# A change to a kernel

A Trainium2 kernel in raw Bass. Each change is traced through the code before it is run; then its result is given, and at the end why.

## The inputs

From the reference program:

~~~python
kernel_name = 'mk_seq_postln_d1_jaxref_r4_21fde0'
_drawn_inputs = setup_inputs
def setup_inputs(seed: int=0):
    np.random.seed(seed)
    _w = jnp.asarray
    def _L0_attn_setup():
        import jax, jax.numpy as jnp
        import numpy as np
        D_MODEL = 512
        NUM_HEADS = 16
        HEAD_DIM = D_MODEL // NUM_HEADS
        def _rotary(x, head_dim):
            T = x.shape[-2]
            pos = jnp.arange(T, dtype=jnp.float32)[:, None]
            dim = jnp.arange(head_dim // 2, dtype=jnp.float32)[None, :]
            angle = pos * (1.0 / jnp.power(10000.0, 2.0 * dim / head_dim))
            cos = jnp.cos(angle)
            sin = jnp.sin(angle)
            x1 = x[..., :head_dim // 2]
            x2 = x[..., head_dim // 2:]
            return jnp.concatenate([x1 * cos - x2 * sin, x2 * cos + x1 * sin], axis=-1)
        key = jax.random.key(seed)
        ks = jax.random.split(key, 9)
        B, T, D, H, HD = (2, 512, D_MODEL, NUM_HEADS, HEAD_DIM)
        s = 1.0 / np.sqrt(D)
        return {'x': jax.random.normal(ks[0], (B, T, D), jnp.float32), 'Wq': jax.random.normal(ks[1], (D, D), jnp.float32) * s, 'bq': jnp.zeros((D,), jnp.float32), 'Wk': jax.random.normal(ks[2], (D, HD), jnp.float32) * s, 'bk': jnp.zeros((HD,), jnp.float32), 'Wv': jax.random.normal(ks[3], (D, HD), jnp.float32) * s, 'bv': jnp.zeros((HD,), jnp.float32), 'Wo': jax.random.normal(ks[4], (D, D), jnp.float32) * s, 'bo': jnp.zeros((D,), jnp.float32)}
    _L0_attn_in = _L0_attn_setup()
    def _L0_ffn_setup():
        import jax, jax.numpy as jnp
        import numpy as np
        EPS = 1e-08
        def _quantize(w):
            gamma = jnp.mean(jnp.abs(w))
            return jnp.clip(jnp.round(w / (gamma + EPS)), -1.0, 1.0)
        def _bitlinear(x, w):
            return jnp.matmul(x, _quantize(w).T)
        key = jax.random.key(seed)
        k1, k2, k3, k4 = jax.random.split(key, 4)
        d, h = (512, 1408)
        x = jax.random.normal(k1, (4, 512, d), dtype=jnp.float32)
        w1 = jax.random.normal(k2, (h, d), dtype=jnp.float32)
        w2 = jax.random.normal(k3, (h, d), dtype=jnp.float32)
        w3 = jax.random.normal(k4, (d, h), dtype=jnp.float32)
        return {'x': x, 'w1': w1, 'w2': w2, 'w3': w3}
    _L0_ffn_in = _L0_ffn_setup()
    _d = {'L0_attn_x': _L0_attn_in['x'], 'L0_attn_Wq': _L0_attn_in['Wq'], 'L0_attn_bq': _L0_attn_in['bq'], 'L0_attn_Wk': _L0_attn_in['Wk'], 'L0_attn_bk': _L0_attn_in['bk'], 'L0_attn_Wv': _L0_attn_in['Wv'], 'L0_attn_bv': _L0_attn_in['bv'], 'L0_attn_Wo': _L0_attn_in['Wo'], 'L0_attn_bo': _L0_attn_in['bo'], 'L0_ffn_w1': _L0_ffn_in['w1'], 'L0_ffn_w2': _L0_ffn_in['w2'], 'L0_ffn_w3': _L0_ffn_in['w3']}
    _x0 = _d['L0_attn_x']
    _d['L0_attn_x'] = jax.random.normal(jax.random.fold_in(jax.random.key(seed), 1), (4, 512, 512), dtype=_x0.dtype)
    del _x0
    return _d
def setup_inputs(seed=0):
    import zlib
    import numpy as np
    out = dict(_drawn_inputs(seed))
    spreads = {'L0_attn_bq': (0.0, 0.553),
     'L0_attn_bk': (0.0, 0.764),
     'L0_attn_bv': (0.0, 0.1),
     'L0_attn_bo': (0.0, 0.1)}
    factors = {}
    for name, (base, spread) in spreads.items():
        noise = np.random.default_rng([zlib.crc32(name.encode()), seed]).standard_normal(out[name].shape)
        drawn = base * np.exp(spread * noise) if base else spread * noise
        out[name] = jnp.asarray(drawn.astype(out[name].dtype))
    for name, factor in factors.items():
        out[name] = (out[name] * factor).astype(out[name].dtype)
    return out
~~~

## The kernel

This version passes the check below. Parts that the changes do not touch are left out, as marked.

~~~python
from contextlib import ExitStack
import numpy as np
import concourse.bass as bass
from concourse import mybir
F32 = mybir.dt.float32
F32R = mybir.dt.float32r
F16 = mybir.dt.float16
ALU = mybir.AluOpType
ACT = mybir.ActivationFunctionType
AX = mybir.AxisListType
RADD = bass.bass_isa.ReduceOp.add
P = 128
B, T, D, H, F = 4, 512, 512, 16, 1408
HD = D // H
DT = D // P
TT = T // P
HG = H * HD // P
HPG = H // HG
FT = F // P
SCALE = float(HD) ** -0.5
LN_EPS = 1e-5
Q_EPS = 1e-8
H_SCALE = 32.0
G_SCALE = 2 * H_SCALE
PTR = HPG
QR = 2
PIECES = 4
SR = 3
UNITS = ["q0", "k", "q1", "q2", "q3"]
BESIDE = (["up0", "up1", "up2", "up3", "q2", "up4", "up5", "up6", "q3"]
          + [f"up{f}" for f in range(7, FT)] + ["", "dn0", "dn1"])
BESIDE += [""] * (H + 1 - len(BESIDE))
ABS_AT = [0, 2, 10]
QUANTISE_AT = list(range(1, 9)) + list(range(11, 15))
def bank_uses(bank):
    uses = ["q0", "q1", "ht0", "ht2"] if bank == "a" else ["k", "vp", "ht1", "vf", "ht3"]
    for h in range(H + 1):
        if h % HPG == 1 and h > HPG and bank == "a":
            uses.append(f"r{h // HPG - 1}")
        use = BESIDE[h]
        if use[:2] == "up" or (use[:1] == "q" and bank == "a"):
            uses.append(use)
        elif use[:2] == "dn" and (int(use[2:]) % 2 == 0) == (bank == "a"):
            uses.append(use)
    uses += ["dn2", f"r{HG - 1}", "wo0", "wo2"] if bank == "a" else ["dn3", "wo1", "wo3"]
    return uses
def at_use(bank, period, use):
    uses = bank_uses(bank)
    early = [u for u in uses if u[:2] not in ("ht", "up", "dn")]
    if isinstance(period, int) and period == 0:
        return early.index(use) + 1
    if isinstance(period, int) and period == B:
        late = [u for u in uses if u[:2] in ("ht", "up", "dn")]
        return len(early) + (B - 1) * len(uses) + late.index(use) + 1
    return len(early) + (period - 1) * len(uses) + uses.index(use) + 1
def layer(nc, xT, x, wq, small, wo, b_rows, w1, w2, w3, table, out):
    with ExitStack() as ctx:
        def sb(name, shape, dt=F32):
            return ctx.enter_context(nc.sbuf_tensor(name, shape, dt))
        def sem(name):
            return ctx.enter_context(nc.semaphore(name))
# ... lines 62 to 65 left out
        q1 = sb("q1", [P, DT * F], F16)
        q2 = sb("q2", [P, DT * F], F16)
        q3 = sb("q3", [P, FT * D], F16)
# ... lines 69 to 86 left out
        rT = sb("rT", [P, T])
        cx = sb("cx", [P, HG, T])
        stat = sb("stat", [P, 2, TT, 6])
        mv = sb("mv", [P, 2, TT, 2])
        rstd = sb("rstd", [P, 2, TT])
        nhalf = sb("nhalf", [P, 1])
        asum = sb("asum", [P, 3])
        atot = sb("atot", [P, 3])
        thr = sb("thr", [P, 3, 2])
        gT = late[:, 0:FT * T].bitcast(F16).rearrange("p (s f t) -> p s f t", s=2, f=FT)
        hT = late[:, FT * T:FT * T + DT * T].bitcast(F16).rearrange("p (s k t) -> p s k t", s=2, k=DT)
        h_sb = late[:, FT * T + DT * T:FT * T + 2 * DT * T].rearrange("p (t d) -> p t d", t=TT)
        xb = late[:, FT * T + 2 * DT * T:FT * T + 3 * DT * T].rearrange("p (t d) -> p t d", t=TT)
        wk_ld = small_sb[:, 0:DT * HD].rearrange("p (k d) -> p k d", k=DT)
# ... lines 101 to 106 left out
        stage = [late[:, n * DT * F:(n + 1) * DT * F] for n in (0, 1, 0)]
# ... lines 108 to 110 left out
        def bank(name):
            return ctx.enter_context(nc.psum_tensor(name, [P, 512], F32))
# ... lines 113 to 122 left out
        w_ffn = [sem(f"w_ffn{n}") for n in range(3)]
        abs_summed = sem("abs_summed")
        abs_total = sem("abs_total")
        thr_step = sem("thr_step")
        compared = sem("compared")
# ... lines 128 to 142 left out
        hi_done = sem("hi_done")
        lo_done = sem("lo_done")
# ... lines 145 to 168 left out
        def stand(engine):
            engine.sem_inc(stood, 1)
        def ain(b, use):
            return at_use("a", b, use)
        def bin_(b, use):
            return at_use("b", b, use)
        def wide(n):
            return (a_ps, a_filled, a_drained, ain) if n % 2 == 0 else (b_ps, b_filled, b_drained, bin_)
        def gated_tile(b, f):
            return raw[:, f % 2, :] if isinstance(b, int) else b_ps[:, :]
        def piece(ap, c):
            return ap[:, c * DT * F // PIECES:(c + 1) * DT * F // PIECES]
        block = ctx.enter_context(nc.Block())
        @block.sync
        def _(sp):
            sp.dma_start(wq_sb[:, :, :], wq.rearrange("(k p) n -> p k n", p=P)).then_inc(wq_in, 16)
            def stack(b, g):
                sp.wait_ge(lo_done, b * len(UNITS) + UNITS.index(f"q{g}") + 1)
                for j in range(HPG):
                    for r in range(4):
                        half = (hi, lo)[r % 2]
                        sp.dma_start(q_st[HD * r:HD * (r + 1), g % QR * HPG + j, :].bitcast(F32),
                                     half[HD * j:HD * (j + 1), :].bitcast(F32)).then_inc(q_in[j], 16)
            def period(b):
                first = isinstance(b, int)
                sp.dma_start(xT_sb[:, :, :].rearrange("p k t -> p (k t)"), xT[b, :, :]).then_inc(xT_in, 16)
                if first:
                    sp.wait_ge(xT_in, 16)
                    sp.dma_start(stage[0], w1).then_inc(w_ffn[0], 16)
                    sp.dma_start(wo_sb[:, :, :], wo.rearrange("(k p) n -> p k n", p=P)).then_inc(wo_in, 16)
                    sp.dma_start(stage[1], w2).then_inc(w_ffn[1], 16)
                stack(b, 0)
                stack(b, 1)
                if not first:
                    sp.wait_ge(normed, (b * 2 - 1) * TT)
                    stand(sp)
                    sp.dma_start(xb, x[b, :, :].rearrange("(t p) d -> p t d", p=P)).then_inc(x_in, 16)
                sp.wait_ge(scored, (b * H + HPG) * TT)
                stand(sp)
                stack(b, 2)
                if first:
                    sp.wait_ge(quantised, PIECES)
                    sp.dma_start(stage[2], w3).then_inc(w_ffn[2], 16)
                sp.wait_ge(scored, (b * H + 2 * HPG) * TT)
                stand(sp)
                stack(b, 3)
                if first:
                    sp.wait_ge(quantised, 2 * PIECES)
                    sp.dma_start(xb, x[b, :, :].rearrange("(t p) d -> p t d", p=P)).then_inc(x_in, 16)
                sp.wait_ge(a_filled, ain(b, "q3"))
                stand(sp)
            period(0)
            with sp.Fori(1, B) as b:
                period(b)
        @block.gpsimd
        def _(pool):
            pool.memset(nhalf[:, :], -0.5).then_inc(nhalf_set, 1)
            pool.wait_ge(nhalf_set, 1)
            def cosines(b, name):
                u = UNITS.index(name)
                if name == "k":
                    pool.wait_ge(b_drained, bin_(b, "k"))
                else:
                    pool.wait_ge(a_drained, ain(b, name))
                pool.wait_ge(rotated, b * len(UNITS) + u)
                pool.tensor_tensor(rot[:, 0, :], raw[:, u % 2, :], cos_sb, ALU.mult).then_inc(cos_done, 1)
            def total(n):
                pool.wait_ge(abs_summed, n + 1)
                pool.partition_all_reduce(atot[:, n:n + 1], asum[:, n:n + 1], P, RADD).then_inc(abs_total, 1)
            def rstds(c, ln):
                for t in range(TT):
                    n = (c * 2 + ln) * TT + t
                    pool.wait_ge(mv_done, n + 1)
                    stand(pool)
                    pool.tensor_scalar(rstd[:, ln, t:t + 1], mv[:, ln, t, 1:2], LN_EPS, None,
                                       ALU.add).then_inc(eps_added, 1)
                    pool.wait_ge(eps_added, n + 1)
                    pool.tensor_tensor(rstd[:, ln, t:t + 1], rstd[:, ln, t:t + 1], nhalf[:, :],
                                       ALU.pow).then_inc(rstd_done, 1)
            def store(c):
                for t in range(TT):
                    pool.wait_ge(normed, (c * 2 + 1) * TT + t + 1)
                    stand(pool)
                    pool.dma_start(out[c, t * P:(t + 1) * P, :], h_sb[:, t, :]).then_inc(stored, 16)
            def period(b):
                first = isinstance(b, int)
                cosines(b, "q0")
                cosines(b, "k")
                cosines(b, "q1")
                if first:
                    total(0)
                    total(1)
                cosines(b, "q2")
                cosines(b, "q3")
                if first:
                    total(2)
                pool.wait_ge(x_in, (b + 1) * 16)
                for t in range(TT):
                    pool.tensor_tensor(xb[:, t, :], xb[:, t, :], bo_sb, ALU.add).then_inc(bo_added, 1)
                if not first:
                    rstds(b - 1, 1)
                    store(b - 1)
                rstds(b, 0)
            pool.wait_ge(table_in, 16)
            pool.wait_ge(b_in, 16)
            period(0)
            with pool.Fori(1, B) as b:
                period(b)
            rstds(B - 1, 1)
            store(B - 1)
            pool.wait_ge(stored, B * TT * 16)
        @block.scalar
        def _(act):
            act.dma_start(small_sb[:, :], small).then_inc(small_in, 16)
            act.dma_start(table_sb[:, :], table).then_inc(table_in, 16)
            act.dma_start(b_sb[:, :], b_rows.partition_broadcast(P)).then_inc(b_in, 16)
            def unit(b, name):
                u = UNITS.index(name)
                seen = b * len(UNITS) + max(u - 1, 0)
                act.wait_ge(cos_done, seen)
                act.wait_ge(swapped, seen)
                if name == "k":
                    act.wait_ge(b_filled, bin_(b, name))
                    act.activation(raw[:, u % 2, :], b_ps[:, :], ACT.Identity,
                                   bias=bias[:, HG:HG + 1]).then_inc(b_drained, 1)
                else:
                    g = int(name[1:])
                    act.wait_ge(a_filled, ain(b, name))
                    act.activation(raw[:, u % 2, :], a_ps[:, :], ACT.Identity, bias=bias[:, g:g + 1],
                                   scale=-SCALE).then_inc(a_drained, 1)
            def h_high(b, t):
                ps, filled, drained, at = wide(t)
                act.wait_ge(filled, at(b, f"ht{t}"))
                act.activation(hT[:, 0, :, t * P:(t + 1) * P], ps[:, :].rearrange("p (k t) -> p k t", k=DT),
                               ACT.Copy, scale=H_SCALE).then_inc(h_hi, 1)
            def tanh(b, f):
                act.wait_ge(a_filled, ain(b, f"up{f}"))
                if f and isinstance(b, int):
                    act.wait_ge(b_drained, bin_(b, f"up{f - 1}"))
                elif f:
                    act.wait_ge(gated, (b - 1) * FT + f)
                act.activation(th[:, :], a_ps[:, :], ACT.Tanh, scale=0.5 / H_SCALE).then_inc(a_drained, 1)
            def g_high(b, f):
                if isinstance(b, int):
                    act.wait_ge(b_drained, bin_(b, f"up{f}"))
                else:
                    act.wait_ge(gated, (b - 1) * FT + f + 1)
                act.activation(gT[:, 0, f, :], gated_tile(b, f), ACT.Copy).then_inc(g_hi, 1)
            def exps(b, h, t):
                n = h * TT + t
                act.wait_ge(maxed, b * H * TT + n + 1)
                if t == 0:
                    act.wait_ge(transposed, b * H * TT + max(h - 1, 0) * TT)
                act.activation(p_sb[:, h % 2, t, :], s_ps[n % SR][:, :], ACT.Exp,
                               bias=sh_sb[:, n % (2 * SR):n % (2 * SR) + 1], scale=-1.0,
                               accum_out=sums[:, h, t:t + 1]).then_inc(expd, 1)
            def move(b, h, k):
                act.wait_ge(transposed, b * H * TT + h * TT + k + 1)
                if h >= PTR:
                    act.wait_ge(ctx_filled, b * HG + (h - PTR) // HPG + 1)
                act.activation(pt_sb[:, h % PTR, k, :], t_ps[k % 2][:, :], ACT.Copy).then_inc(pt_act, 1)
            def norm_row(b, g):
                act.wait_ge(a_filled, ain(b, f"r{g}"))
                act.wait_ge(ctx_done, b * HG + g)
                act.activation(rT[:, :], a_ps[:, :], ACT.Copy).then_inc(a_drained, 1)
            def period(b):
                first = isinstance(b, int)
                unit(b, "q0")
                unit(b, "k")
                act.wait_ge(b_filled, bin_(b, "vp"))
                act.activation(vp_sb, b_ps[:, :], ACT.Copy).then_inc(b_drained, 1)
                unit(b, "q1")
                if not first:
                    for t in range(TT):
                        h_high(b, t)
                owed = ""
                for h in range(H + 1):
                    use = BESIDE[h]
                    if first and use[:1] != "q":
                        use = ""
                    if owed:
                        g_high(b, int(owed[2:]))
                    if h < H:
                        exps(b, h, 0)
                        exps(b, h, 1)
                    owed = use if use[:2] == "up" else ""
                    if h % HPG == 1 and h > HPG:
                        norm_row(b, h // HPG - 1)
                    if h < H:
                        exps(b, h, 2)
                    if use[:2] == "up":
                        tanh(b, int(use[2:]))
                    if use[:1] == "q":
                        unit(b, use)
                    if h >= 1:
                        move(b, h - 1, 0)
                    if h < H:
                        exps(b, h, 3)
                    if h >= 1:
                        move(b, h - 1, 2)
                    if first and h in ABS_AT:
                        n = ABS_AT.index(h)
                        act.wait_ge(w_ffn[n], 16)
                        act.activation((q1, q2, q3)[n][:, :], stage[n], ACT.Abs,
                                       accum_out=asum[:, n:n + 1]).then_inc(abs_summed, 1)
                norm_row(b, HG - 1)
            act.wait_ge(bias_scaled, 1)
            period(0)
            with act.Fori(1, B) as b:
                period(b)
            for t in range(TT):
# ... lines 380 to 383 left out
        @block.vector
        def _(dve):
            dve.wait_ge(small_in, 16)
            dve.tensor_scalar(bias[:, 0:HG], bias[:, 0:HG], -SCALE, None, ALU.mult).then_inc(bias_scaled, 1)
            dve.tensor_copy(wk_sb[:, :, :, :], wk_ld.unsqueeze(2).broadcast_to([P, DT, HPG, HD])
                            ).then_inc(wk_repeated, 1)
            def thresholds(n):
                dve.wait_ge(abs_total, n + 1)
                dve.tensor_scalar(thr[:, n, 0:1], atot[:, n:n + 1], 1.0 / (D * F), Q_EPS, ALU.mult,
                                  ALU.add).then_inc(thr_step, 1)
                dve.wait_ge(thr_step, 3 * n + 1)
                dve.tensor_scalar(thr[:, n, 1:2], thr[:, n, 0:1], -0.5, None, ALU.mult).then_inc(thr_step, 1)
                dve.wait_ge(thr_step, 3 * n + 2)
                dve.tensor_scalar(thr[:, n, 0:1], thr[:, n, 0:1], 0.5, None, ALU.mult).then_inc(thr_step, 1)
                dve.wait_ge(thr_step, 3 * n + 3)
            def quantise(n, c):
                q, w = piece((q1, q2, q3)[n], c), piece(stage[n], c)
                dve.tensor_scalar(q, w, thr[:, n, 1:2], None, ALU.is_lt).then_inc(compared, 1)
                dve.wait_ge(compared, n * PIECES + c + 1)
                dve.scalar_tensor_tensor(out=q, in0=w, scalar=thr[:, n, 0:1], in1=q, op0=ALU.is_gt,
                                         op1=ALU.subtract).then_inc(quantised, 1)
            def unit(b, name):
                u = UNITS.index(name)
                n = b * len(UNITS) + u
                if name == "k":
                    dve.wait_ge(b_drained, bin_(b, "k"))
                else:
                    dve.wait_ge(a_drained, ain(b, name))
                dve.wait_ge(lo_done, n)
                stand(dve)
                dve.stream_shuffle(rot[:, 1, :], raw[:, u % 2, :],
                                   [(i + HD // 2) % HD for i in range(HD)]).then_inc(swapped, 1)
                dve.wait_ge(swapped, n + 1)
                dve.tensor_tensor(rot[:, 1, :], rot[:, 1, :], sin_sb, ALU.mult).then_inc(sin_done, 1)
                dve.wait_ge(sin_done, n + 1)
                dve.wait_ge(cos_done, n + 1)
                dve.tensor_tensor(rot[:, 1, :], rot[:, 0, :], rot[:, 1, :], ALU.add).then_inc(rotated, 1)
                dve.wait_ge(rotated, n + 1)
                if name == "k":
                    dve.tensor_copy(k_st[0:64, :], rot[0:64, 1, :]).then_inc(k_ready, 1)
                    dve.tensor_copy(k_st[64:128, :], rot[64:128, 1, :]).then_inc(hi_done, 1)
                    dve.wait_ge(hi_done, n + 1)
                    dve.tensor_tensor(k_st[64:128, :], rot[64:128, 1, :], k_st[64:128, :].bitcast(F32),
                                      ALU.subtract).then_inc(lo_done, 1)
                else:
                    g = int(name[1:])
                    for j in range(HPG):
                        dve.wait_ge(q_in[j], (b * HG + g) * 16 * 4)
                    dve.tensor_copy(hi[:, :], rot[:, 1, :]).then_inc(hi_done, 1)
                    dve.wait_ge(hi_done, n + 1)
                    dve.tensor_tensor(lo[:, :], rot[:, 1, :], hi[:, :].bitcast(F32),
                                      ALU.subtract).then_inc(lo_done, 1)
            def h_low(b, t):
                ps, filled, drained, at = wide(t)
                dve.wait_ge(h_hi, (b - 1) * TT + t + 1)
                dve.scalar_tensor_tensor(out=hT[:, 1, :, t * P:(t + 1) * P],
                                         in0=ps[:, :].rearrange("p (k t) -> p k t", k=DT), scalar=H_SCALE,
                                         in1=hT[:, 0, :, t * P:(t + 1) * P], op0=ALU.mult,
                                         op1=ALU.subtract).then_inc(drained, 1)
            def gate(b, f):
                dve.wait_ge(b_filled, bin_(b, f"up{f}"))
                dve.wait_ge(a_drained, ain(b, f"up{f}"))
                if isinstance(b, int):
                    if f >= 2:
                        dve.wait_ge(g_low_done, f - 1)
                    dve.scalar_tensor_tensor(out=raw[:, f % 2, :], in0=th[:, :], scalar=1.0, in1=b_ps[:, :],
                                             op0=ALU.add, op1=ALU.mult).then_inc(b_drained, 1)
                else:
                    dve.scalar_tensor_tensor(out=b_ps[:, :], in0=th[:, :], scalar=1.0, in1=b_ps[:, :],
                                             op0=ALU.add, op1=ALU.mult).then_inc(gated, 1)
            def g_low(b, f):
                dve.wait_ge(g_hi, (b - 1) * FT + f + 1)
                dve.tensor_tensor(gT[:, 1, f, :], gated_tile(b, f), gT[:, 0, f, :], ALU.subtract
                                  ).then_inc(g_low_done if isinstance(b, int) else b_drained, 1)
            def stats(c, ln, t, src):
                n = (c * 2 + ln) * TT + t
                dve.bn_stats(stat[:, ln, t, :], src[:, t, :]).then_inc(stat_done, 1)
                dve.wait_ge(stat_done, n + 1)
                stand(dve)
                dve.bn_aggr(mv[:, ln, t, :], stat[:, ln, t, :]).then_inc(mv_done, 1)
            def norm(c, ln, t, src):
                dve.wait_ge(rstd_done, (c * 2 + ln) * TT + t + 1)
                dve.tensor_scalar(h_sb[:, t, :], src[:, t, :], mv[:, ln, t, 0:1], rstd[:, ln, t:t + 1],
                                  ALU.subtract, ALU.mult).then_inc(normed, 1)
            def ffn_out(b, t):
                ps, filled, drained, at = wide(t)
                dve.wait_ge(filled, at(b, f"dn{t}"))
                dve.scalar_tensor_tensor(out=h_sb[:, t, :], in0=ps[:, :], scalar=1.0 / G_SCALE, in1=h_sb[:, t, :],
                                         op0=ALU.mult, op1=ALU.add).then_inc(drained, 1)
                dve.wait_ge(drained, at(b, f"dn{t}"))
                stats(b - 1, 1, t, h_sb)
            def row_max(b, h, t):
                n = h * TT + t
                dve.wait_ge(scored, b * H * TT + n + 1)
                dve.tensor_reduce(sh_sb[:, n % (2 * SR):n % (2 * SR) + 1], s_ps[n % SR][:, :], AX.X,
                                  ALU.min).then_inc(maxed, 1)
            def move(b, h, k):
                dve.wait_ge(transposed, b * H * TT + h * TT + k + 1)
                if h >= PTR:
                    dve.wait_ge(ctx_filled, b * HG + (h - PTR) // HPG + 1)
                dve.tensor_copy(pt_sb[:, h % PTR, k, :], t_ps[k % 2][:, :]).then_inc(pt_dve, 1)
            def reciprocals(b, g):
                dve.wait_ge(expd, b * H * TT + (g + 1) * HPG * TT)
                hs = slice(g * HPG, (g + 1) * HPG)
                dve.wait_ge(rexp_done, b * HG + g)
                dve.reciprocal(rc[:, hs, :], sums[:, hs, :]).then_inc(recip_done, 1)
                dve.wait_ge(recip_done, b * HG + g + 1)
                dve.tensor_copy(rexp[:, :, :, :], rc[:, hs, :].rearrange("p j t -> p t j").unsqueeze(3)
                                .broadcast_to([P, TT, HPG, HD])).then_inc(rexp_done, 1)
            def normalise(b, g):
                dve.wait_ge(ctx_filled, b * HG + g + 1)
                dve.wait_ge(a_drained, ain(b, f"r{g}"))
                dve.tensor_tensor(cx[:, g, :], c_ps[:, :], rT[:, :], ALU.mult).then_inc(ctx_done, 1)
            def period(b):
                first = isinstance(b, int)
                if first:
                    dve.wait_ge(table_in, 16)
                unit(b, "q0")
                unit(b, "k")
                if first:
                    dve.wait_ge(b_in, 16)
                else:
                    h_low(b, 0)
                    h_low(b, 1)
                dve.wait_ge(b_filled, bin_(b, "vf"))
                dve.tensor_tensor(v_sb[:, :, :], b_ps[:, 0:TT * HD].rearrange("p (t d) -> p t d", t=TT),
                                  bv_sb.unsqueeze(1).broadcast_to([P, TT, HD]), ALU.add
                                  ).then_inc(b_drained, 1)
                if not first:
                    h_low(b, 2)
                    h_low(b, 3)
                unit(b, "q1")
                owed = ""
                for h in range(H + 1):
                    use = BESIDE[h]
                    if first and use[:1] != "q":
                        use = ""
                    if h < H:
                        row_max(b, h, 0)
                    if owed:
                        g_low(b, int(owed[2:]))
                    if h < H:
                        row_max(b, h, 1)
                        row_max(b, h, 2)
                    if h % HPG == 0 and h:
                        reciprocals(b, h // HPG - 1)
                    owed = use if use[:2] == "up" else ""
                    if h >= 1:
                        move(b, h - 1, 1)
                    if h % HPG == 1 and h > HPG:
                        normalise(b, h // HPG - 1)
                    if h < H:
                        row_max(b, h, 3)
                    if use[:2] == "up":
                        gate(b, int(use[2:]))
                    if h >= 1:
                        move(b, h - 1, 3)
                    if use[:1] == "q":
                        unit(b, use)
                    if use[:2] == "dn":
                        ffn_out(b, int(use[2:]))
                    if first and h in QUANTISE_AT:
                        n, c = divmod(QUANTISE_AT.index(h), PIECES)
                        if c == 0:
                            thresholds(n)
                        quantise(n, c)
                if not first:
                    norm(b - 1, 1, 0, h_sb)
                    norm(b - 1, 1, 1, h_sb)
                    ffn_out(b, 2)
                normalise(b, HG - 1)
                if not first:
                    ffn_out(b, 3)
                    norm(b - 1, 1, 2, h_sb)
                    norm(b - 1, 1, 3, h_sb)
                dve.wait_ge(normed, b * 2 * TT)
                for t in range(TT):
                    ps, filled, drained, at = wide(t)
                    dve.wait_ge(bo_added, b * TT + t + 1)
                    dve.wait_ge(filled, at(b, f"wo{t}"))
                    dve.tensor_tensor(xb[:, t, :], ps[:, :], xb[:, t, :], ALU.add).then_inc(drained, 1)
                    dve.wait_ge(drained, at(b, f"wo{t}"))
                    stats(b, 0, t, xb)
                    if t == 1:
# ... lines 568 to 585 left out
        def _(pe):
            pe.wait_ge(wq_in, 16)
            def project_q(b, g):
                pe.wait_ge(a_drained, ain(b, f"q{g}") - 1)
                for k in range(DT):
                    mm = pe.matmul(a_ps[:, :], wq_sb[:, k, g * P:(g + 1) * P], xT_sb[:, k, :],
                                   start=(k == 0), stop=(k == DT - 1))
                mm.then_inc(a_filled, 1)
            def turn_h(b, t):
                ps, filled, drained, at = wide(t)
                pe.wait_ge(normed, (b - 1) * 2 * TT + t + 1)
                pe.wait_ge(drained, at(b, f"ht{t}") - 1)
                for k in range(DT):
                    mm = pe.transpose(ps[:, k * P:(k + 1) * P], h_sb[:, t, k * P:(k + 1) * P], id_sb)
                mm.then_inc(filled, 1)
            def up(b, f, half):
                ps, filled, drained, at = wide(half)
                w = (q1v, q2v)[half]
                if f == 0 and half == 0:
                    pe.wait_ge(b_drained, bin_(b, "ht3"))
                pe.wait_ge(drained, at(b, f"up{f}") - 1)
                for k in range(DT):
                    for s in range(2):
                        mm = pe.matmul(ps[:, :], w[:, k, f * P:(f + 1) * P], hT[:, s, k, :],
                                       start=(k == 0 and s == 0), stop=(k == DT - 1 and s == 1))
                mm.then_inc(filled, 1)
            def down(b, t):
                ps, filled, drained, at = wide(t)
                pe.wait_ge(drained, at(b, f"dn{t}") - 1)
                for f in range(FT):
                    if t == 0 and isinstance(b, int):
                        pe.wait_ge(g_low_done, f + 1)
                    elif t == 0:
                        pe.wait_ge(b_drained, bin_(b, f"up{f}"))
                    for s in range(2):
                        mm = pe.matmul(ps[:, :], gT[:, s, f, t * P:(t + 1) * P], q3v[:, f, :],
                                       start=(f == 0 and s == 0), stop=(f == FT - 1 and s == 1))
                mm.then_inc(filled, 1)
            def score(b, h, t):
                n = h * TT + t
                pe.wait_ge(expd, b * H * TT + max(n - SR + 1, 0))
                if t == 0:
                    pe.wait_ge(q_in[h % HPG], (b * HG + h // HPG + 1) * 16 * 4)
                if n == 0:
                    pe.wait_ge(lo_done, b * len(UNITS) + UNITS.index("k") + 1)
                pe.matmul(s_ps[n % SR][:, :], q_st[:, h % (QR * HPG), t * P:(t + 1) * P], k_st[:, :],
                          start=True, stop=True).then_inc(scored, 1)
            def turn(b, h, k):
                pe.wait_ge(expd, b * H * TT + (h + 1) * TT)
                if k % 2 == 0:
                    pe.wait_ge(pt_act, b * H * 2 + h * 2 + k // 2)
                else:
                    pe.wait_ge(pt_dve, b * H * 2 + h * 2 + k // 2)
                for t in range(TT):
                    mm = pe.transpose(t_ps[k % 2][:, t * P:(t + 1) * P], p_sb[:, h % 2, t, k * P:(k + 1) * P],
                                      id_sb)
                mm.then_inc(transposed, 1)
            def context(b, g):
                pe.wait_ge(rexp_done, b * HG + g + 1)
                pe.wait_ge(a_drained, ain(b, f"r{g}") - 1)
                for t in range(TT):
                    mm = pe.transpose(a_ps[:, t * P:(t + 1) * P], rexp[:, t, :, :].rearrange("p j d -> p (j d)"),
                                      id_sb)
                mm.then_inc(a_filled, 1)
                pe.wait_ge(ctx_done, b * HG + g)
                pe.wait_ge(pt_act, b * H * 2 + (g + 1) * HPG * 2)
                pe.wait_ge(pt_dve, b * H * 2 + (g + 1) * HPG * 2)
                for k in range(TT):
                    for j in range(HPG):
                        mm = pe.matmul(c_ps[HD * j:HD * (j + 1), :], v_sb[:, k, :],
                                       pt_sb[:, (g * HPG + j) % PTR, k, :], start=(k == 0), stop=(k == TT - 1))
                mm.then_inc(ctx_filled, 1)
            def period(b):
# ... lines 659 to 680 left out
                for t in range(TT):
                    mm = pe.matmul(b_ps[:, t * HD:(t + 1) * HD], vp_sb[:, t * P:(t + 1) * P], eye4_sb,
                                   start=True, stop=True)
                mm.then_inc(b_filled, 1)
                if not first:
                    turn_h(b, 2)
                    turn_h(b, 3)
                for h in range(H + 1):
# ... lines 689 to 703 left out
                        turn(b, h - 1, 1)
                    if h < H:
                        score(b, h, 3)
                    if use[:2] == "up":
                        up(b, int(use[2:]), 1)
                    if use[:2] == "dn":
                        down(b, int(use[2:]))
                    if h >= 1:
                        turn(b, h - 1, 2)
                        turn(b, h - 1, 3)
                if not first:
                    down(b, 2)
                context(b, HG - 1)
                if not first:
                    down(b, 3)
                if first:
                    pe.wait_ge(wo_in, 16)
                for t in range(TT):
                    ps, filled, drained, at = wide(t)
                    pe.wait_ge(drained, at(b, f"wo{t}") - 1)
                    for g in range(HG):
                        if t == 0:
                            pe.wait_ge(ctx_done, b * HG + g + 1)
                        mm = pe.matmul(ps[:, :], cx[:, g, t * P:(t + 1) * P], wo_sb[:, g, :],
                                       start=(g == 0), stop=(g == HG - 1))
                    mm.then_inc(filled, 1)
            period(0)
            pe.wait_ge(quantised, 3 * PIECES)
            with pe.Fori(1, B) as b:
                period(b)
# ... lines 734 to 740 left out
def table():
    f32 = np.float32
    pairs = np.arange(HD // 2, dtype=f32)
    step = (f32(1) / np.power(f32(10000), f32(2) * pairs / f32(HD))).astype(f32)
    angle = (np.arange(T, dtype=f32)[:, None] * step[None, :]).T
    cos, sin = np.cos(angle).astype(f32), np.sin(angle).astype(f32)
    return np.concatenate([np.tile(np.concatenate([cos, cos]), (HPG, 1)),
                           np.tile(np.concatenate([-sin, sin]), (HPG, 1)),
                           np.eye(P, dtype=f32), np.tile(np.eye(HD, dtype=f32), (HPG, 1))], axis=1)
def kernel(L0_attn_x, L0_attn_Wq, L0_attn_bq, L0_attn_Wk, L0_attn_bk, L0_attn_Wv, L0_attn_bv, L0_attn_Wo,
# ... lines 751 to 753 left out
    def rows(a, tiles):
        return np.ascontiguousarray(a.reshape(tiles, P, -1).transpose(1, 0, 2).reshape(P, -1))
    x = np.asarray(L0_attn_x)
    arrays = {
# ... lines 758 to 760 left out
        "small": np.concatenate([rows(np.asarray(L0_attn_Wk), DT), rows(np.asarray(L0_attn_Wv), DT),
                                 np.asarray(L0_attn_bq).reshape(HG, P).T,
                                 np.tile(np.asarray(L0_attn_bk), HPG).reshape(P, 1)], axis=1),
# ... lines 764 to 771 left out
    aps = [nc.dram_tensor(f"in_{n}", a.shape, mybir.dt.from_np(a.dtype), kind="ExternalInput").ap()
           for n, a in arrays.items()]
    out = nc.dram_tensor("out", (B, T, D), F32, kind="ExternalOutput").ap()
# ... lines 775 to 778 left out
~~~

## The check

Each version is built for the chip and then run in the instruction-level simulator with its race detector on. The run must end, and the outputs must be finite and agree with the reference within bounds. A version can fail by a data race, a semaphore race, a deadlock, NaN or inf, wrong values, a read of memory that it has not written, or a refusal by the build. The simulator fills memory that was never written with NaN and refuses most reads of bytes that still belong to an earlier tile.

## Change 1, to the kernel above

~~~diff
--- before.py
+++ after.py
@@ -28,10 +28,10 @@
 SR = 3
 UNITS = ["q0", "k", "q1", "q2", "q3"]
 BESIDE = (["up0", "up1", "up2", "up3", "q2", "up4", "up5", "up6", "q3"]
-          + [f"up{f}" for f in range(7, FT)] + ["", "dn0", "dn1"])
-BESIDE += [""] * (H + 1 - len(BESIDE))
-ABS_AT = [0, 2, 10]
-QUANTISE_AT = list(range(1, 9)) + list(range(11, 15))
+          + [f"up{f}" for f in range(7, FT)] + ["dn0", "dn1", "dn2", "dn3"])
+DOWN_CUT = 7
+ABS_AT = [0, 0, 1, 1, 2, 3, 4, 5, 9, 9, 10, 10]
+QUANTISE_AT = [2, 3, 4, 5, 6, 7, 8, 9, 11, 12, 13, 14]
 def bank_uses(bank):
     uses = ["q0", "q1", "ht0", "ht2"] if bank == "a" else ["k", "vp", "ht1", "vf", "ht3"]
     for h in range(H + 1):
@@ -42,7 +42,7 @@
             uses.append(use)
         elif use[:2] == "dn" and (int(use[2:]) % 2 == 0) == (bank == "a"):
             uses.append(use)
-    uses += ["dn2", f"r{HG - 1}", "wo0", "wo2"] if bank == "a" else ["dn3", "wo1", "wo3"]
+    uses += [f"r{HG - 1}", "wo0", "wo2"] if bank == "a" else ["wo1", "wo3"]
     return uses
 def at_use(bank, period, use):
     uses = bank_uses(bank)
@@ -90,8 +90,8 @@
         mv = sb("mv", [P, 2, TT, 2])
         rstd = sb("rstd", [P, 2, TT])
         nhalf = sb("nhalf", [P, 1])
-        asum = sb("asum", [P, 3])
-        atot = sb("atot", [P, 3])
+        asum = sb("asum", [P, 3, PIECES])
+        atot = sb("atot", [P, 3, PIECES])
         thr = sb("thr", [P, 3, 2])
         gT = late[:, 0:FT * T].bitcast(F16).rearrange("p (s f t) -> p s f t", s=2, f=FT)
         hT = late[:, FT * T:FT * T + DT * T].bitcast(F16).rearrange("p (s k t) -> p s k t", s=2, k=DT)
@@ -183,10 +183,12 @@
         def _(sp):
             sp.dma_start(wq_sb[:, :, :], wq.rearrange("(k p) n -> p k n", p=P)).then_inc(wq_in, 16)
             def stack(b, g):
-                sp.wait_ge(lo_done, b * len(UNITS) + UNITS.index(f"q{g}") + 1)
+                sp.wait_ge(hi_done, b * len(UNITS) + UNITS.index(f"q{g}") + 1)
                 for j in range(HPG):
-                    for r in range(4):
+                    for r in (0, 2, 1, 3):
                         half = (hi, lo)[r % 2]
+                        if j == 0 and r == 1:
+                            sp.wait_ge(lo_done, b * len(UNITS) + UNITS.index(f"q{g}") + 1)
                         sp.dma_start(q_st[HD * r:HD * (r + 1), g % QR * HPG + j, :].bitcast(F32),
                                      half[HD * j:HD * (j + 1), :].bitcast(F32)).then_inc(q_in[j], 16)
             def period(b):
@@ -194,11 +196,14 @@
                 sp.dma_start(xT_sb[:, :, :].rearrange("p k t -> p (k t)"), xT[b, :, :]).then_inc(xT_in, 16)
                 if first:
                     sp.wait_ge(xT_in, 16)
-                    sp.dma_start(stage[0], w1).then_inc(w_ffn[0], 16)
+                    sp.dma_start(stage[0][:, 0:DT * F // 2], w1[:, 0:DT * F // 2]).then_inc(w_ffn[0], 16)
+                stack(b, 0)
+                if first:
+                    sp.dma_start(stage[0][:, DT * F // 2:], w1[:, DT * F // 2:]).then_inc(w_ffn[0], 16)
+                    sp.dma_start(stage[1], w2).then_inc(w_ffn[1], 16)
+                stack(b, 1)
+                if first:
                     sp.dma_start(wo_sb[:, :, :], wo.rearrange("(k p) n -> p k n", p=P)).then_inc(wo_in, 16)
-                    sp.dma_start(stage[1], w2).then_inc(w_ffn[1], 16)
-                stack(b, 0)
-                stack(b, 1)
                 if not first:
                     sp.wait_ge(normed, (b * 2 - 1) * TT)
                     stand(sp)
@@ -232,9 +237,25 @@
                     pool.wait_ge(a_drained, ain(b, name))
                 pool.wait_ge(rotated, b * len(UNITS) + u)
                 pool.tensor_tensor(rot[:, 0, :], raw[:, u % 2, :], cos_sb, ALU.mult).then_inc(cos_done, 1)
-            def total(n):
-                pool.wait_ge(abs_summed, n + 1)
-                pool.partition_all_reduce(atot[:, n:n + 1], asum[:, n:n + 1], P, RADD).then_inc(abs_total, 1)
+            def thresholds(n):
+                pool.wait_ge(abs_summed, (n + 1) * PIECES)
+                pool.partition_all_reduce(atot[:, n, :], asum[:, n, :], P, RADD).then_inc(abs_total, 1)
+                pool.wait_ge(abs_total, n + 1)
+                pool.tensor_tensor(atot[:, n, 0:2], atot[:, n, 0:2], atot[:, n, 2:4], ALU.add).then_inc(thr_step, 1)
+                pool.wait_ge(thr_step, 5 * n + 1)
+                pool.tensor_tensor(atot[:, n, 0:1], atot[:, n, 0:1], atot[:, n, 1:2], ALU.add).then_inc(thr_step, 1)
+                pool.wait_ge(thr_step, 5 * n + 2)
+                pool.tensor_scalar(thr[:, n, 0:1], atot[:, n, 0:1], 1.0 / (D * F), Q_EPS, ALU.mult,
+                                   ALU.add).then_inc(thr_step, 1)
+                pool.wait_ge(thr_step, 5 * n + 3)
+                pool.tensor_scalar(thr[:, n, 1:2], thr[:, n, 0:1], -0.5, None, ALU.mult).then_inc(thr_step, 1)
+                pool.wait_ge(thr_step, 5 * n + 4)
+                pool.tensor_scalar(thr[:, n, 0:1], thr[:, n, 0:1], 0.5, None, ALU.mult).then_inc(thr_step, 1)
+                pool.wait_ge(thr_step, 5 * n + 5)
+            def below(n, c):
+                w = piece(stage[n], c)
+                pool.tensor_tensor(piece((q1, q2, q3)[n], c), w, thr[:, n, 1:2].broadcast_to(w.shape),
+                                   ALU.is_lt).then_inc(compared, 1)
             def rstds(c, ln):
                 for t in range(TT):
                     n = (c * 2 + ln) * TT + t
@@ -256,12 +277,23 @@
                 cosines(b, "k")
                 cosines(b, "q1")
                 if first:
-                    total(0)
-                    total(1)
+                    thresholds(0)
+                    below(0, 0)
+                    below(0, 1)
                 cosines(b, "q2")
+                if first:
+                    below(0, 2)
+                    below(0, 3)
+                    thresholds(1)
+                    below(1, 0)
+                    below(1, 1)
                 cosines(b, "q3")
                 if first:
-                    total(2)
+                    below(1, 2)
+                    below(1, 3)
+                    thresholds(2)
+                    for c in range(PIECES):
+                        below(2, c)
                 pool.wait_ge(x_in, (b + 1) * 16)
                 for t in range(TT):
                     pool.tensor_tensor(xb[:, t, :], xb[:, t, :], bo_sb, ALU.add).then_inc(bo_added, 1)
@@ -327,6 +359,14 @@
                 if h >= PTR:
                     act.wait_ge(ctx_filled, b * HG + (h - PTR) // HPG + 1)
                 act.activation(pt_sb[:, h % PTR, k, :], t_ps[k % 2][:, :], ACT.Copy).then_inc(pt_act, 1)
+            def abs_sum(i):
+                n, c = divmod(i, PIECES)
+                if c == 0:
+                    act.wait_ge(w_ffn[n], 16)
+                if i == PIECES // 2:
+                    act.wait_ge(w_ffn[n], 32)
+                act.activation(piece((q1, q2, q3)[n], c), piece(stage[n], c), ACT.Abs,
+                               accum_out=asum[:, n, c:c + 1]).then_inc(abs_summed, 1)
             def norm_row(b, g):
                 act.wait_ge(a_filled, ain(b, f"r{g}"))
                 act.wait_ge(ctx_done, b * HG + g)
@@ -367,10 +407,8 @@
                     if h >= 1:
                         move(b, h - 1, 2)
                     if first and h in ABS_AT:
-                        n = ABS_AT.index(h)
-                        act.wait_ge(w_ffn[n], 16)
-                        act.activation((q1, q2, q3)[n][:, :], stage[n], ACT.Abs,
-                                       accum_out=asum[:, n:n + 1]).then_inc(abs_summed, 1)
+                        for i in range(ABS_AT.count(h)):
+                            abs_sum(ABS_AT.index(h) + i)
                 norm_row(b, HG - 1)
             act.wait_ge(bias_scaled, 1)
             period(0)
@@ -387,22 +425,12 @@
             dve.tensor_scalar(bias[:, 0:HG], bias[:, 0:HG], -SCALE, None, ALU.mult).then_inc(bias_scaled, 1)
             dve.tensor_copy(wk_sb[:, :, :, :], wk_ld.unsqueeze(2).broadcast_to([P, DT, HPG, HD])
                             ).then_inc(wk_repeated, 1)
-            def thresholds(n):
-                dve.wait_ge(abs_total, n + 1)
-                dve.tensor_scalar(thr[:, n, 0:1], atot[:, n:n + 1], 1.0 / (D * F), Q_EPS, ALU.mult,
-                                  ALU.add).then_inc(thr_step, 1)
-                dve.wait_ge(thr_step, 3 * n + 1)
-                dve.tensor_scalar(thr[:, n, 1:2], thr[:, n, 0:1], -0.5, None, ALU.mult).then_inc(thr_step, 1)
-                dve.wait_ge(thr_step, 3 * n + 2)
-                dve.tensor_scalar(thr[:, n, 0:1], thr[:, n, 0:1], 0.5, None, ALU.mult).then_inc(thr_step, 1)
-                dve.wait_ge(thr_step, 3 * n + 3)
             def quantise(n, c):
                 q, w = piece((q1, q2, q3)[n], c), piece(stage[n], c)
-                dve.tensor_scalar(q, w, thr[:, n, 1:2], None, ALU.is_lt).then_inc(compared, 1)
                 dve.wait_ge(compared, n * PIECES + c + 1)
                 dve.scalar_tensor_tensor(out=q, in0=w, scalar=thr[:, n, 0:1], in1=q, op0=ALU.is_gt,
                                          op1=ALU.subtract).then_inc(quantised, 1)
-            def unit(b, name):
+            def pairs(b, name):
                 u = UNITS.index(name)
                 n = b * len(UNITS) + u
                 if name == "k":
@@ -415,9 +443,13 @@
                                    [(i + HD // 2) % HD for i in range(HD)]).then_inc(swapped, 1)
                 dve.wait_ge(swapped, n + 1)
                 dve.tensor_tensor(rot[:, 1, :], rot[:, 1, :], sin_sb, ALU.mult).then_inc(sin_done, 1)
+            def rotate(b, name):
+                n = b * len(UNITS) + UNITS.index(name)
                 dve.wait_ge(sin_done, n + 1)
                 dve.wait_ge(cos_done, n + 1)
                 dve.tensor_tensor(rot[:, 1, :], rot[:, 0, :], rot[:, 1, :], ALU.add).then_inc(rotated, 1)
+            def halves(b, name):
+                n = b * len(UNITS) + UNITS.index(name)
                 dve.wait_ge(rotated, n + 1)
                 if name == "k":
                     dve.tensor_copy(k_st[0:64, :], rot[0:64, 1, :]).then_inc(k_ready, 1)
@@ -498,8 +530,10 @@
                 first = isinstance(b, int)
                 if first:
                     dve.wait_ge(table_in, 16)
-                unit(b, "q0")
-                unit(b, "k")
+                for name in ("q0", "k"):
+                    pairs(b, name)
+                    rotate(b, name)
+                    halves(b, name)
                 if first:
                     dve.wait_ge(b_in, 16)
                 else:
@@ -512,7 +546,8 @@
                 if not first:
                     h_low(b, 2)
                     h_low(b, 3)
-                unit(b, "q1")
+                pairs(b, "q1")
+                rotate(b, "q1")
                 owed = ""
                 for h in range(H + 1):
                     use = BESIDE[h]
@@ -522,6 +557,10 @@
                         row_max(b, h, 0)
                     if owed:
                         g_low(b, int(owed[2:]))
+                    if h and BESIDE[h - 1][:1] == "q":
+                        rotate(b, BESIDE[h - 1])
+                    if h > 1 and BESIDE[h - 2][:1] == "q":
+                        halves(b, BESIDE[h - 2])
                     if h < H:
                         row_max(b, h, 1)
                         row_max(b, h, 2)
@@ -536,26 +575,24 @@
                         row_max(b, h, 3)
                     if use[:2] == "up":
                         gate(b, int(use[2:]))
+                    if use[:1] == "q":
+                        pairs(b, use)
+                    if h == 1:
+                        halves(b, "q1")
+                    if first and h in QUANTISE_AT:
+                        quantise(*divmod(QUANTISE_AT.index(h), PIECES))
                     if h >= 1:
                         move(b, h - 1, 3)
-                    if use[:1] == "q":
-                        unit(b, use)
-                    if use[:2] == "dn":
-                        ffn_out(b, int(use[2:]))
-                    if first and h in QUANTISE_AT:
-                        n, c = divmod(QUANTISE_AT.index(h), PIECES)
-                        if c == 0:
-                            thresholds(n)
-                        quantise(n, c)
-                if not first:
-                    norm(b - 1, 1, 0, h_sb)
-                    norm(b - 1, 1, 1, h_sb)
-                    ffn_out(b, 2)
+                    if use[:2] == "dn" and h < H:
+                        t = int(use[2:])
+                        ffn_out(b, t)
+                        if t:
+                            norm(b - 1, 1, t - 1, h_sb)
                 normalise(b, HG - 1)
                 if not first:
-                    ffn_out(b, 3)
-                    norm(b - 1, 1, 2, h_sb)
-                    norm(b - 1, 1, 3, h_sb)
+                    ffn_out(b, TT - 1)
+                    norm(b - 1, 1, TT - 2, h_sb)
+                    norm(b - 1, 1, TT - 1, h_sb)
                 dve.wait_ge(normed, b * 2 * TT)
                 for t in range(TT):
                     ps, filled, drained, at = wide(t)
@@ -609,10 +646,11 @@
                         mm = pe.matmul(ps[:, :], w[:, k, f * P:(f + 1) * P], hT[:, s, k, :],
                                        start=(k == 0 and s == 0), stop=(k == DT - 1 and s == 1))
                 mm.then_inc(filled, 1)
-            def down(b, t):
+            def down(b, t, tiles=range(FT)):
                 ps, filled, drained, at = wide(t)
-                pe.wait_ge(drained, at(b, f"dn{t}") - 1)
-                for f in range(FT):
+                if tiles[0] == 0:
+                    pe.wait_ge(drained, at(b, f"dn{t}") - 1)
+                for f in tiles:
                     if t == 0 and isinstance(b, int):
                         pe.wait_ge(g_low_done, f + 1)
                     elif t == 0:
@@ -620,7 +658,8 @@
                     for s in range(2):
                         mm = pe.matmul(ps[:, :], gT[:, s, f, t * P:(t + 1) * P], q3v[:, f, :],
                                        start=(f == 0 and s == 0), stop=(f == FT - 1 and s == 1))
-                mm.then_inc(filled, 1)
+                if tiles[-1] == FT - 1:
+                    mm.then_inc(filled, 1)
             def score(b, h, t):
                 n = h * TT + t
                 pe.wait_ge(expd, b * H * TT + max(n - SR + 1, 0))
@@ -707,15 +746,13 @@
                     if use[:2] == "up":
                         up(b, int(use[2:]), 1)
                     if use[:2] == "dn":
-                        down(b, int(use[2:]))
+                        down(b, int(use[2:]), range(FT) if h < H else range(DOWN_CUT))
                     if h >= 1:
                         turn(b, h - 1, 2)
                         turn(b, h - 1, 3)
-                if not first:
-                    down(b, 2)
                 context(b, HG - 1)
                 if not first:
-                    down(b, 3)
+                    down(b, TT - 1, range(DOWN_CUT, FT))
                 if first:
                     pe.wait_ge(wo_in, 16)
                 for t in range(TT):
~~~

### Trace

1. Hunks in order.
- `BESIDE` gains dn2, dn3. `DOWN_CUT`, `ABS_AT` and `QUANTISE_AT` are set anew.
- `bank_uses` drops its trailing dn2 and dn3.
- `asum` and `atot` become [P,3,4].
- SP `stack` starts on `hi_done` and waits `lo_done` before its first lo copy.
- SP loads w1 in two halves on `w_ffn[0]`, with stack(0) between them. The w2 and wo loads move.
- Pool gets `thresholds` (atot, thr, thr_step) and `below` (q1..q3, compared).
- ACT gets `abs_sum` by pieces.
- DVE loses thresholds and the is_lt; `unit` becomes pairs, rotate and halves, spread over h.
- DVE ffn_out and norm move into the h loop.
- PE `down` takes a range of tiles, and dn3 is split round context(3).

2. Bank order. BESIDE is up0-3, q2, up4-6, q3, up7-10 (h=9..12), dn0..dn3 (h=13..16): 17 entries, which is H+1. Bank a ends r2, dn0, dn2, r3, wo0, wo2; bank b ends dn1, dn3, wo1, wo3. PE issues down(3) for tiles 0..6 at h=16, then context(3) on a, then tiles 7..10 on b. Only tile 0 has start and waits `drained`; only tile 10 has stop and increments `filled`. Does anything write bank b between the parts? turn uses t_ps, and context uses a_ps and c_ps. One increment per use remains, so at_use agrees.

3. DVE around dn. At h=13..15 ffn_out(0..2) run, then norm(b-1,1,t-1). Can norm(…,0) at h=14 hang on `rstd_done`? Pool reaches `rstds(b-1, 1)` after cosines(q3), the x_in wait and four adds, and needs mv_done for row 0 only, which ffn_out(0) gave at h=13. The adds need x_in, whose load waits `normed` at (2b-1)*4, reached in the prior period. PE dn2 waits for dn0's drain (h=13), and context(3) for dn2's drain (h=15). At h=16 `h < H` skips dn3, and ffn_out(3) comes after normalise. No cycle is found.

4. Split rotary. For q1, pairs and rotate run before the loop and halves at h=1; q2 uses h=4, 5, 6 and q3 uses h=8, 9, 10. Is rot[:,1] overwritten too soon? pairs(q2) in period 0 waits `lo_done` at 3, which halves(q1) supplies. rot[:,0] is rewritten by cosines(q2) only after `rotated` at 3. Head 4 needs q_in at 128 (halves at h=1), head 8 needs 192 (halves at h=6), head 12 needs 256 (halves at h=10). halves(q2) waits q_in at 128, from a stack that waits on nothing later. The units still raise hi_done and lo_done in the order q0, k, q1, q2, q3.

5. stack. Reading hi from hi_done on is safe: hi is complete then, and its next overwrite waits `dve.wait_ge(q_in[j], (b * HG + g) * 16 * 4)`, all four copies. Copies r=1 and r=3 follow the lo wait for every j, because j=0 takes that wait before any lo copy. The four copies share q_in[j], but every wait asks for a multiple of 64. The next group's copies are issued only after halves has seen the previous full count. No partial count is used.

6. Quantisation on Pool. Each n adds 5 to thr_step, with waits 5n+1..5n+5; abs_total waits n+1. ACT runs pieces 0,1 at h=0; 2,3 at h=1; 4..7 at h=2..5; 8,9 at h=9; 10,11 at h=10. DVE quantise(0,0) at h=2 waits compared at 1, which needs abs_summed at 4 from ACT h=1. quantise(0,2) at h=4 sits behind cosines(q2), whose a_drained comes from ACT's unit at h=4, ahead of the wait. quantise(1,0) at h=6 needs abs_summed 8 (h=5). quantise(1,2) at h=8 sits behind cosines(q3), drained at h=8. quantise(2,0) at h=11 needs abs_summed 12 (h=10). w3 waits quantised at 4 (h=5). No cycle shows.

7. Who writes and reads the bytes? ACT writes every q piece and asum column before `abs_summed`; Pool waits all four, then overwrites q with is_lt; DVE waits `compared`. Pool's operands are all in SBUF and the [P,1] threshold is broadcast to [P,1408]. stage[2] reuses stage[0] after quantised 4, which implies ACT, Pool and DVE have finished there. xb starts at late word 9728 and overlaps stage[1] (5632..11263); its load waits quantised 8, which covers all stage[1] readers. asum and atot grow by 72 bytes per partition in all.

8. The w1 load. SP issues
`sp.dma_start(stage[0][:, 0:DT * F // 2], w1[:, 0:DT * F // 2]).then_inc(w_ffn[0], 16)`,
then stack(b, 0), then
`sp.dma_start(stage[0][:, DT * F // 2:], w1[:, DT * F // 2:]).then_inc(w_ffn[0], 16)`.
ACT at i=0 does `act.wait_ge(w_ffn[n], 16)` and reads piece 0 and piece 1, words 0..2815, exactly the first half. At i=2 it waits 32 for words 2816..5631.
The wait at 32 is the full sum. Does 16 mean the first half has landed?

9. What orders the second half's increments after the first's, or after ACT's wait? Between the two issues SP waits only `hi_done` at 1 and `lo_done` at 1. Those come from DVE's q0 unit, fed by wq, xT, small and table, none of them by w1. SP never waits on w_ffn[0], and no engine waits on it before DVE's halves(q0). ACT's wait at 16 comes after exps(0,0,3), so after q_in[0] reached 64. Nothing makes SP issue the second half after ACT's wait. Both halves, 1.4 MB each, can therefore be in flight on one semaphore.

10. Does issue from one queue order the completions? In the Trainium skill's page "DMA: Bandwidth & Descriptors", completion is not FIFO per issuing engine, and with two DMAs in flight on one semaphore, early engine increments of the later one can fill the count while the earlier is still landing. That is likely this case: for instance 15 engines of the first and one of the second reach 16 with part of the first half not landed. The wait at 16 may then be met by different increments, and the abs reads could then see stale words.

11. Are other semaphores used alike? w_ffn[1] and w_ffn[2] have one DMA each; wo_in has one; x_in's next load follows normed rows that consumed the previous one; q_in closed in step 5. Only w_ffn[0] has a wait at a partial sum.

12. Limits: parts of kernel and period (PE lines 689 to 703, DVE 568 to 585, and others) are left out. SP's body is printed whole.

13. Weighing. Bank counts, rotary split, Pool thresholds and buffer reuse close. The fault left is likely `act.wait_ge(w_ffn[0], 16)` with two unordered +16 DMAs. If so, it is structural, and a race detector can meet it whatever the simulated timing. The forecast is a semaphore race, most likely reported at ACT's first abs piece in period 0. The doubt is whether the detector treats two DMAs of one queue as ordered.

Verdict before the run: it fails with a semaphore race (chance of passing: 22 in 100).

### Result

The version was refused by the build.

~~~text
AssertionError: tensor_tensor on nc.gpsimd: is_lt with in0 dt.float32, in1 dt.float32 and out dt.float16 has no Pool-engine datapath: with a floating-point out the Pool engine runs only pow, or add, subtract and mult on floating-point inputs (neuron-cc: NCC_IBIR766 "the Pool engine only supports pow/add/subtract/mult for float TensorTensor", or NCC_IXCG966 / NCC_IXCG083 when in0 is a 32- or 64-bit integer); use nc.vector.tensor_tensor
  line 228, in layer: @block.gpsimd
  line 306, in _: period(0)
  line 281, in period: below(0, 0)
  line 257, in below: pool.tensor_tensor(piece((q1, q2, q3)[n], c), w, thr[:, n, 1:2].broadcast_to(w.shape),
~~~

## Trying a fix

The build refuses `below(0, 0)`: Pool's `tensor_tensor` receives `is_lt` with two float32 inputs and a float16 output. The message allows Pool only pow, or add, subtract and mult on floating-point inputs, when the output is floating point. The change set this off by moving the compare from DVE into `below`; all 12 `below` calls share it. One repair is to use an engine that runs the compare. DVE ran it before, so only that line returns, while Pool keeps the thresholds and `QUANTISE_AT` keeps its spread. DVE must then wait `thr_step` at 5n+5, when both thresholds stand. Steps 8 to 10 name another concern behind the refusal: two w1 halves unordered on `w_ffn[0]`. On that reading SP must wait 16 before issuing the second.

~~~diff
--- before.py
+++ after.py
@@ -200,4 +200,5 @@
                 stack(b, 0)
                 if first:
+                    sp.wait_ge(w_ffn[0], 16)
                     sp.dma_start(stage[0][:, DT * F // 2:], w1[:, DT * F // 2:]).then_inc(w_ffn[0], 16)
                     sp.dma_start(stage[1], w2).then_inc(w_ffn[1], 16)
@@ -253,8 +254,4 @@
                 pool.tensor_scalar(thr[:, n, 0:1], thr[:, n, 0:1], 0.5, None, ALU.mult).then_inc(thr_step, 1)
                 pool.wait_ge(thr_step, 5 * n + 5)
-            def below(n, c):
-                w = piece(stage[n], c)
-                pool.tensor_tensor(piece((q1, q2, q3)[n], c), w, thr[:, n, 1:2].broadcast_to(w.shape),
-                                   ALU.is_lt).then_inc(compared, 1)
             def rstds(c, ln):
                 for t in range(TT):
@@ -279,20 +276,10 @@
                 if first:
                     thresholds(0)
-                    below(0, 0)
-                    below(0, 1)
                 cosines(b, "q2")
                 if first:
-                    below(0, 2)
-                    below(0, 3)
                     thresholds(1)
-                    below(1, 0)
-                    below(1, 1)
                 cosines(b, "q3")
                 if first:
-                    below(1, 2)
-                    below(1, 3)
                     thresholds(2)
-                    for c in range(PIECES):
-                        below(2, c)
                 pool.wait_ge(x_in, (b + 1) * 16)
                 for t in range(TT):
@@ -428,4 +415,7 @@
             def quantise(n, c):
                 q, w = piece((q1, q2, q3)[n], c), piece(stage[n], c)
+                if c == 0:
+                    dve.wait_ge(thr_step, 5 * n + 5)
+                dve.tensor_scalar(q, w, thr[:, n, 1:2], None, ALU.is_lt).then_inc(compared, 1)
                 dve.wait_ge(compared, n * PIECES + c + 1)
                 dve.scalar_tensor_tensor(out=q, in0=w, scalar=thr[:, n, 0:1], in1=q, op0=ALU.is_gt,
~~~

DVE ran this compare before the change, so the refusal should go. The wait at 5n+5 orders it after ACT's abs pieces through Pool. It adds no cycle: thresholds 0, 1 and 2 need ACT at h=1, 5 and 10, and DVE asks at h=2, 6 and 11. SP's wait at 16 orders the second w1 half after the first. The remaining risk is a fault in the moved dn or rotary steps, partly behind left-out lines; a pass is likelier. Chance of passing: 77 in 100.

The patched version passed the check.

The run confirms that the refusal is gone and that this order of waits ends without a reported race; the patched version was not run on a chip. The patch cures the build fault but gives up the comparison on Pool and the overlap of the two w1 halves. "SP must wait 16" is too strong: ACT could wait 32 at i=0, or the second half could have its own semaphore. No run tested that hunk alone.

## Why change 1 failed

The deciding rule comes from the message, and it turns on instruction kind, operator, dtypes and engine; no semaphore value or timing enters into it. Before the change the comparison stood on DVE as a `tensor_scalar`, with the threshold as a [P, 1] scalar, and every printed Pool `tensor_tensor` used mult, add or pow, so the rule refused none of them.

On a chip. The build refuses this version, so no program exists and nothing reaches a chip.

The trace in hindsight. The wrong step is 7: its "then overwrites q with is_lt" rests on a Pool instruction that the build refuses. It accepted the new instruction with "Pool's operands are all in SBUF and the [P,1] threshold is broadcast to [P,1408]". That tests memory and shape but leaves the operator and the output dtype unchecked on this engine. The printed code gave a warning: its comparisons stood only on DVE, and this one changed both engine and instruction kind while writing an `F16` tile.

Steps 9, 10 and 13 named another concern: two +16 DMAs on `w_ffn[0]` with ACT waiting at 16. The verdict that the version fails was right, but not by the semaphore race it forecast: the build refused before any simulation. Step 13's "The fault left is" was also false, since the comparison on Pool was left. The patched version orders the two loads, so its pass does not show whether the check would have reported them. What "DMA: Bandwidth & Descriptors" says of two DMAs in flight on one semaphore, cited in step 10, stands without a run.

To carry over. When a change moves an elementwise operation to Pool or turns a tensor_scalar into a tensor_tensor with a broadcast operand, check the operator together with the input and output dtypes for that instruction on that engine. By the build's message, a Pool tensor_tensor with a floating-point output runs only pow, or add, subtract and mult on floating-point inputs.
